# A change to a kernel

A Trainium2 kernel in raw Bass. Each change is traced through the code before it is run; then its result is given, and at the end why.

## The inputs

From the reference program:

~~~python
kernel_name = 'mk_flamingo_gated_d1_seqx_r8_b4b61e'
~~~

The reference program's inputs, by name, type and shape:

~~~text
x: float32 [16, 128, 128]
ctx_2048: float32 [16, 128, 256]
mask_BxS2_fk1: float32 [16, 128]
g_xattn: float32 [1]
g_ffn: float32 [1]
L0_xattn_W_src: float32 [256, 256]
L0_xattn_b_src: float32 [256]
L0_xattn_W_tgt: float32 [128, 128]
L0_xattn_b_tgt: float32 [128]
L0_xattn_W_out: float32 [128, 256]
L0_xattn_b_out: float32 [128]
L0_ffn_w1: float32 [8, 352, 128]
L0_ffn_w2: float32 [8, 128, 352]
L0_ffn_w3: float32 [8, 352, 128]
L0_ffn_new_w1: float32 [1, 352, 128]
L0_ffn_new_w2: float32 [1, 128, 352]
L0_ffn_new_w3: float32 [1, 352, 128]
L0_ffn_gate_weight: float32 [8, 128]
L0_ffn_new_gate_weight: float32 [1, 128]
L0_ffn_gate_bias: float32 [1]
~~~

## The kernel

This version passes the check below. Parts that the changes do not touch are left out, as marked.

~~~python
from contextlib import ExitStack
import concourse.bass as bass
from concourse import mybir
ALU = mybir.AluOpType
ACT = mybir.ActivationFunctionType
AX = mybir.AxisListType
F32 = mybir.dt.float32
BF16 = mybir.dt.bfloat16
I32 = mybir.dt.int32
F32R = mybir.dt.float32r
P = 128
NB = 16
D = 128
FC = 2
H, HD = 8, 16
HP = 32
UN = 4
NG = NB // UN
GT = UN * P
NE, HID = 9, 352
CH = [0, 128, 224]
NC = len(CH)
KH_POOL, KH_DVE = 1, 2
HH, RH = H // 2, P // 2
NT = 2 * NB + NE - 1
TR = 8
PARTS = [slice(0, 4), slice(4, 8), slice(8, 12), slice(12, 14), slice(14, 16)]
RW = D + 2
SUMMED, BY_PE = 2, (1, 2, 3)
C_ID, C_WEIGHT = D, D + 1
CAP = NB * P + P
EARLY = (TR, TR)
TILES = EARLY + (NT - sum(EARLY),)
PACK, SHIFT = TR // 2, NE
NOWHERE = 1 << 20
SCALE = HD ** -0.5
MASKED = -1.0e30
LN_EPS = 1e-5
TOP_EPS = 1e-20
KNEE = 8.0
FLOOR = -88.72
STRETCH = 1024.0
SWITCH = 3
FIRST = {"ident": P, "head_rows": HH, "gates": 2, "b_key": 1, "b_qry": 1, "b_val": D}
CONSTS = {"mask_t": NB, "b_res": D, "rows_below": P, "experts": NE, "first_rows": NE, "first_ids": 2 * UN, "nowhere": 1, "gate_b": NE, "rows_of": P, "blocks": NB}
ROW_CONSTS = {"first_tiles": NE, "experts_upto": NE * NE, "tiles": NT, "digits": NT}
ROUNDER = 1.5 * 2.0 ** 23
NCTX, WARM = 3, 24
def build(nc, x, ctxT, mask, first, consts, row_consts, w_srcT, w_tgtT, w_outT, w13T, w2T, gateT, x_rows, y_rows, out):
    with ExitStack() as ctx:
        def sb(name, shape, dt=F32):
            return ctx.enter_context(nc.sbuf_tensor(name, shape, dt))
        def ps(name, shape):
            return ctx.enter_context(nc.psum_tensor(name, shape, F32))
        def sem(name):
            return ctx.enter_context(nc.semaphore(name))
# ... lines 57 to 77 left out
        qT = sb("qT", [P, (NB + 1) * P])
        vals, factors = sb("vals", [P, NB, H, HD + 1]), sb("factors", [P, NB, HD + 1])
        v_cur = sb("v_cur", [P, UN, H, HP])
        less, probs = sb("less", [P, 2, H]), sb("probs", [P, 2, H, P])
# ... lines 82 to 86 left out
        GZ = UN * NE
        z, logits, sigs = sb("z", [P, GZ]), sb("logits", [P, GZ + 1]), sb("sigs", [P, GZ + 1])
        over = sb("over", [P, GZ])
        key = sb("key", [P, UN, NE])
        top, top_at = sb("top", [P, UN, 8]), sb("top_at", [P, UN, 8], mybir.dt.uint32)
        choices, chosen_of = sb("choices", [P, 2, UN, NE]), sb("chosen_of", [P, 2, UN, NE])
        slots_of = sb("slots_of", [P, 2, UN, NE])
        both = sb("both", [P, UN, NE], BF16)
        total, sel_sig = sb("total", [P, UN]), sb("sel_sig", [P, 2, UN])
        placed = sb("placed", [P, 2, UN + 1, NE])
        rows_below, ones = sb("rows_below", [P, P], BF16), sb("ones", [P, P], BF16)
        slot_f, slot = sb("slot_f", [P, 2, UN]), sb("slot", [P, 2, 2, UN], I32)
        stage = sb("stage", [P, 2, 2, UN, RW])
        in_tiles, tile_count, tiles_of = sb("in_tiles", [1, NE]), sb("tile_count", [1, NE]), sb("tiles_of", [1, NE])
        upto, end, jump = sb("upto", [1, NE, NE]), sb("end", [1, NE]), sb("jump", [1, NE])
        reach, step_of, used = sb("reach", [1, NE + 1]), sb("step_of", [1, NE]), sb("used", [1, NE + 1])
        jumped, row_f, row_of = sb("jumped", [1, NT, NE]), sb("row_f", [1, NT]), sb("row_of", [1, NT], I32)
        passed, expert_f = sb("passed", [1, NT, NE]), sb("expert_f", [1, NT])
        digits, packed_f = sb("digits", [1, NT]), sb("packed_f", [1, NT // PACK])
        experts_packed = sb("experts_packed", [1, NT // PACK + 1], I32)
        pads = sb("pads", [P, NE, RW])
        ids_in = sb("ids_in", [P, TR], I32)
        xg, xg_high, xg_low, ids, zero = sb("xg", [P, TR, RW]), sb("xg_high", [P, 2, P], F32R), sb("xg_low", [P, 2, P], F32R), sb("ids", [P, TR], I32), sb("zero", [P, 1], I32)
        flat = [t[:].rearrange("p a h t -> p (a h t)") for t in (probs, probsT)]
        gated, hid = (flat[0][:, i * 2 * HID:(i + 1) * 2 * HID].rearrange("p (r h) -> p r h", r=2) for i in range(2))
        hidT = flat[1][:, 0:2 * NC * P].rearrange("p (r c t) -> p r c t", r=2, c=NC)
        yt = flat[1][:, 2 * NC * P:2 * NC * P + TR * D].rearrange("p (r d) -> p r d", r=TR)
        kheads = sb("kheads", [P, HH, NB * P])
        ys = kheads[:].rearrange("p h t -> p (h t)")[:, 0:2 * NB * D].rearrange("p (b c d) -> p b c d", b=NB, c=2)
        chosen_rows = kheads[:].rearrange("p h t -> p (h t)")[:, 2 * NB * D:(2 + SUMMED) * NB * P].rearrange("p (s b t) -> p s b t", s=SUMMED, b=NB)
        token, apart = sb("token", [P, SUMMED]), sb("apart", [P, SUMMED, NB])
        w13_high, w13_low = sb("w13_high", [P, NE, 2, HID], F32R), sb("w13_low", [P, NE, 2, HID], F32R)
        with ExitStack() as projections:
            mask_b, ctx_r, xn1, xn1T, kT = (projections.enter_context(nc.sbuf_tensor(n, shape, F32)) for n, shape in (
                ("mask_b", [P, NB * P]), ("ctx_r", [P, NCTX, FC, GT]), ("xn1", [P, 2, UN, D]), ("xn1T", [P, 2, GT]), ("kT", [P, 2, GT])))
        w2 = sb("w2", [P, NE, NC, D])
        score_ps = ps("score_ps", [P, 2, H, P])
        pt_ps = ps("pt_ps", [P, 2, UN, P])
        ps_a, ps_b = ps("ps_a", [P, GT]), ps("ps_b", [P, GT])
        bank = [score_ps[:, i // 2, UN * (i % 2):UN * (i % 2) + UN, :] for i in range(4)]
        bank += [pt_ps[:, 0, :, :], pt_ps[:, 1, :, :]]
        bank = [b.rearrange("p a t -> p (a t)") for b in bank] + [ps_a[:, :], ps_b[:, :]]
        ld_src, ld_first, ld_rest, ld_tgt, ld_out, ld_gate, ld_row = (sem(n) for n in (
            "ld_src", "ld_first", "ld_rest", "ld_tgt", "ld_out", "ld_gate", "ld_row"))
        ones_set = sem("ones_set")
        ld_x = [sem(f"ld_x{n}") for n in range(NG)]
        ld_ctx, ld_msk = [sem(f"ld_ctx{n}") for n in range(NG)], [sem(f"ld_msk{n}") for n in range(NG)]
        ld_w2, st_pad = sem("ld_w2"), sem("st_pad")
        ld_w13 = [sem(f"ld_w13_{n}") for n in range(NE // 3)]
        st_rows = [sem(f"st_rows{n}") for n in range(UN)]
        ld_tile = [sem(f"ld_tile{n}") for n in range(TR)]
        st_last = [sem(f"st_last{n}") for n in range(UN)]
        st_y = [sem(f"st_y{n}") for n in range(TR)]
        ld_y = [sem(f"ld_y{n}") for n in range(len(PARTS))]
        x2_stored, x2_back, st_out = sem("x2_stored"), sem("x2_back"), sem("st_out")
        dve_chain, act_chain, pool_set, table_chain = sem("dve_chain"), sem("act_chain"), sem("pool_set"), sem("table_chain")
        scaled_w = sem("scaled_w")
        stats1, var1, rstd1, ln1 = sem("stats1"), sem("var1"), sem("rstd1"), sem("ln1")
        scale1 = sem("scale1")
        xn1_turned, xn1_copied = sem("xn1_turned"), sem("xn1_copied")
        v_mm, k_mm, q_mm, r_mm = sem("v_mm"), sem("k_mm"), sem("q_mm"), sem("r_mm")
        v_done, k_done, q_done, r_done = sem("v_done"), sem("k_done"), sem("q_done"), sem("r_done")
        kh_pool, kh_dve, kh_act, res_done, bias_set = sem("kh_pool"), sem("kh_dve"), sem("kh_act"), sem("res_done"), sem("bias_set")
        v_set, scores, lessened, prob = (sem(n) for n in ("v_set", "scores", "lessened", "prob"))
        pt_a, pt_b, pt_copied, pv, o_copied = sem("pt_a"), sem("pt_b"), sem("pt_copied"), sem("pv"), sem("o_copied")
        o_turned, rdened, normed, ul_turned, ul_copied = (sem(n) for n in ("o_turned", "rdened", "normed", "ul_turned", "ul_copied"))
        o_mm, x2_done, eps_added, var2, rstd2, ln2 = (sem(n) for n in (
            "o_mm", "x2_done", "eps_added", "var2", "rstd2", "ln2"))
        lg_mm, lg_kept, lg_ready, sig_exp, route_chain = (sem(n) for n in (
            "lg_mm", "lg_kept", "lg_ready", "sig_exp", "route_chain"))
        spaced = sem("spaced")
        ids_cast, ids_copied, kept, w_high, w_low = sem("ids_cast"), sem("ids_copied"), sem("kept"), sem("w_high"), sem("w_low")
        pad_set, chosen, ranked, ranks_kept, weighed, label_set, rows_known, table_set = (sem(n) for n in (
            "pad_set", "chosen", "ranked", "ranks_kept", "weighed", "label_set", "rows_known", "table_set"))
        x_turned, x_high, x_low, h1_mm, h3_mm, silu_done, hid_done = (sem(n) for n in (
            "x_turned", "x_high", "x_low", "h1_mm", "h3_mm", "silu_done", "hid_done"))
        hid_turned, hid_copied, y_mm, y_done, y_added = (sem(n) for n in ("hid_turned", "hid_copied", "y_mm", "y_done", "y_added"))
        last_copied, st_zero, token_known, row_chosen, summed, last_out, last_added = sem("last_copied"), sem("st_zero"), sem("token_known"), sem("row_chosen"), sem("summed"), sem("last_out"), sem("last_added")
        block = ctx.enter_context(nc.Block())
        def turns(step):
            for k in range(NB + 1):
                step(k, k % UN, k // UN)
        def routed(k, r, at):
            group, rest = divmod(k - at, UN)
            return group if r == at % UN and 0 <= group < NG else None
        def on(k, lag):
            return 0 <= k - lag < NB
        def after(b, n):
            return b >= n
        def tile_turns(step, between):
            for k in range(NT + 3):
                step(k, k % TR, k // TR)
                between(k)
        def has(k, lag):
            return 0 <= k - lag < NT
        def sum_bank(u):
            return bank[(2, 3, 6, 7)[u]]
        def in_switch(k):
            return k == SWITCH
        def is_last(t):
            return t == NT - 1
        @block.sync
        def _(sp):
            def load_x(n):
                sp.dma_start(xs[:, n * UN:(n + 1) * UN, :], x[:, n * UN:(n + 1) * UN, :]).then_inc(ld_x[n], 16)
            def load_ctx(j):
                cols = slice(j * GT, (j + 1) * GT)
                sp.dma_start(ctx_r[:, j % NCTX, :, :], ctxT[:, :, cols]).then_inc(ld_ctx[j], 16)
            def load_mask(j):
                cols = slice(j * GT, (j + 1) * GT)
                sp.dma_start(mask_b[:, cols], mask[cols].partition_broadcast(P)).then_inc(ld_msk[j], 16)
            def load_w13(n):
                sp.dma_start(w13_low[:, 3 * n:3 * n + 3].bitcast(F32), w13T[3 * n:3 * n + 3].rearrange("e p a b -> p e a b")).then_inc(ld_w13[n], 16)
# ... lines 200 to 219 left out
            sp.dma_start(x_rows[0:NE * CAP].rearrange("(p n r) w -> p n (r w)", p=P, r=NE),
                         pads[:].rearrange("p r w -> p (r w)").unsqueeze(1).to_broadcast([P, CAP // P, NE * RW])).then_inc(st_pad, 16)
            sp.wait_ge(scores, 2 * UN + 1)
            sp.dma_start(w2[:], w2T.rearrange("e p a b -> p e a b")).then_inc(ld_w2, 16)
            sp.dma_start(y_rows.rearrange("(p n) d -> p n d", p=P), pads[:, 0:1, 0:D].to_broadcast([P, 2 * NB, D])).then_inc(st_zero, 16)
            out_tok = out.rearrange("b t d -> (b t) d").rearrange("(p n) d -> p n d", p=P)
            AHEAD = 4
            for n in range(len(EARLY)):
                if n == 1:
                    sp.wait_ge(x2_done, NB * 2 - 1)
# ... lines 230 to 232 left out
                for p in range(UN):
                    sp.wait_ge(st_rows[p], (NG - len(EARLY) + n) * 32)
                for r in range(TR):
                    if n >= 1:
                        sp.wait_ge(ids_cast, (n - 1) * TR + r + 1)
                        sp.wait_ge(y_done, (n - 1) * TR + r + 1)
                    row = rows[r] if r < AHEAD else sp.value_load(row_of[0:1, n * TR + r:n * TR + r + 1], min_val=0, max_val=NE * CAP)
                    sp.dma_start(xg[:, r, :], x_rows[bass.ds(row, P), :]).then_inc(ld_tile[r], 16)
            sp.wait_ge(rows_known, len(TILES))
            for p in range(UN):
                sp.wait_ge(st_last[p], 32)
            for t in range(sum(EARLY), NT):
                sp.wait_ge(ids_cast, t + 1 - TR)
                sp.wait_ge(y_done, t + 1 - TR)
                row = sp.value_load(row_of[0:1, t:t + 1], min_val=0, max_val=NE * CAP)
                sp.dma_start(xg[:, t % TR, :], x_rows[bass.ds(row, P), :]).then_inc(ld_tile[t % TR], 16)
            sp.wait_ge(x2_stored, 16)
            sp.wait_ge(ln2, NB)
            sp.dma_start(xs[:], out_tok).then_inc(x2_back, 16)
            for r in range(TR):
                sp.wait_ge(st_y[r], (NT // TR - (1 if r >= TR - SUMMED else 0)) * 16)
            y_tok = y_rows.rearrange("(p n c) d -> p n c d", p=P, c=2)
            sp.wait_ge(x2_back, 16)
            for g, here in enumerate(PARTS):
                sp.dma_start(ys[:, here, :, :], y_tok[:, here, :, :]).then_inc(ld_y[g], 16)
            for g, here in enumerate(PARTS):
                sp.wait_ge(y_added, 2 * g + 2)
                sp.dma_start(out_tok[:, here, :], xs[:, here, :]).then_inc(st_out, 16)
            sp.wait_ge(st_out, 16 * len(PARTS))
        @block.scalar
        def _(act):
            act.dma_start(xs[:, 0:UN, :], x[:, 0:UN, :]).then_inc(ld_x[0], 16)
            act.dma_start(fst[:], first).then_inc(ld_first, 16)
            act.dma_start(w_out[:], w_outT).then_inc(ld_out, 16)
            act.dma_start(xs[:, UN:2 * UN, :], x[:, UN:2 * UN, :]).then_inc(ld_x[1], 16)
            act.dma_start(cst[:], consts).then_inc(ld_rest, 16)
            def norm(j):
                act.wait_ge(rstd1, j + 1)
                if j >= 2:
                    act.wait_ge(xn1_turned, j - 1)
                for b in range(UN):
                    at = j * UN + b
                    last = nc.scalar.activation(xn1[:, j % 2, b, :], xs[:, at, :], ACT.Identity, scale=rs1[:, at:at + 1], bias=off1[:, at:at + 1])
                last.then_inc(ln1, 1)
            def high(e):
                act.wait_ge(ld_w13[e // 3], 16)
                nc.scalar.copy(w13_high[:, e], w13_low[:, e].bitcast(F32)).then_inc(w_high, 1)
            norm(0)
            def scale_out():
                act.wait_ge(ld_out, 16)
                nc.scalar.activation(tgates[:], gates[:], ACT.Tanh).then_inc(act_chain, 1)
                act.wait_ge(act_chain, 1)
                nc.scalar.activation(w_outg[:], w_out[:], ACT.Copy, scale=tgates[:, 0:1]).then_inc(scaled_w, 1)
            def scale_bias():
                act.wait_ge(ld_rest, 16)
                nc.scalar.activation(b_resg[:], b_res[:], ACT.Copy, scale=tgates[:, 0:1]).then_inc(scaled_w, 1)
            act.wait_ge(ld_first, 16)
            for j in range(NG):
# ... lines 291 to 298 left out
                for h in range(KH_DVE, HH):
                    last = nc.scalar.activation(kheads[:, h, j * GT:(j + 1) * GT], kT[:, j % 2, :], ACT.Copy,
                                                scale=head_rows[:, h:h + 1])
                last.then_inc(kh_act, 1)
                if j == 0:
# ... lines 304 to 306 left out
            def exps(k, r, half):
                act.wait_ge(lessened, 2 * k + half + 1)
                if after(k, 2):
                    act.wait_ge(pt_b, k - 1)
                for h in range(half * UN, (half + 1) * UN):
                    last = nc.scalar.activation(probs[:, r % 2, h, :], score_ps[:, r % 2, h, :], ACT.Exp,
                                                bias=less[:, r % 2, h:h + 1])
                last.then_inc(prob, 1)
            def step(k, r, i):
# ... lines 316 to 335 left out
                if k < 2:
                    high(7 + k)
                if routed(k, r, 6) is not None:
                    sigmoid_exps(routed(k, r, 6))
            def sigmoid_exps(g):
                act.wait_ge(lg_ready, g + 1)
                if g >= 1:
                    act.wait_ge(weighed, g)
                nc.scalar.activation(sigs[:], logits[:], ACT.Exp, scale=-1.0).then_inc(sig_exp, 1)
            def turned_back(k):
                act.wait_ge(ul_turned, k - 1)
                if k >= 4:
                    act.wait_ge(o_mm, min(k - 3, NB))
                low, high = 0 if on(k, 2) else 1, 2 if on(k, 3) else 1
                nc.scalar.copy(ulT[:, k % 2, low:high, :], ps_b[:, low * P:high * P].rearrange("p (a t) -> p a t", a=high - low)).then_inc(ul_copied, 1)
            turns(step)
            nc.scalar.preload_act_table(ACT.Silu)
            turned_back(NB + 1)
            def tile(k, r, i):
                if has(k, 0) and not in_switch(k):
                    act.wait_ge(x_turned, k + 1)
                    if k >= 2:
                        act.wait_ge(h3_mm, k - 1)
                    nc.scalar.copy(xg_high[:, r % 2, :], bank[6][:, 0:P]).then_inc(x_high, 1)
                if has(k, 1):
                    t, q = k - 1, (r - 1) % 2
                    act.wait_ge(h1_mm, t + 1)
                    if t >= 2:
                        act.wait_ge(hid_done, t - 1)
                    nc.scalar.activation(gated[:, q, :], bank[q][:, 0:HID], ACT.Silu).then_inc(silu_done, 1)
                if k == SWITCH - 1:
                    turned_back(NB + 2)
                if has(k, 3) and not in_switch(k):
                    t, place = k - 3, (r - 3) % TR
                    turn = i if r >= 3 else i - 1
                    act.wait_ge(y_mm, t + 1)
                    if t >= TR:
                        act.wait_ge(st_y[place], turn * 16)
                    nc.scalar.activation(yt[:, place, :], bank[1 if is_last(t) else 5][:, 0:D], ACT.Copy, scale=xg[:, place, C_WEIGHT:C_WEIGHT + 1]).then_inc(y_done, 1)
                if has(k, 2) and not is_last(k - 2) and not in_switch(k):
                    t, q = k - 2, r % 2
                    act.wait_ge(hid_turned, t + 1)
                    if t >= 2:
                        act.wait_ge(y_mm, t - 1)
                    nc.scalar.copy(hidT[:, q, :, :], bank[4][:, 0:NC * P].rearrange("p (c t) -> p c t", c=NC)).then_inc(hid_copied, 1)
            def between(k):
                if k == SWITCH - 1:
                    nc.scalar.preload_act_table(ACT.Exp)
                    sigmoid_exps(NG - 1)
                    nc.scalar.preload_act_table(ACT.Silu)
            tile_turns(tile, between)
            for u in range(BY_PE[0]):
                act.wait_ge(summed, u + 1)
                nc.scalar.copy(chosen_rows[:, 0, u * UN:(u + 1) * UN, :], sum_bank(u).rearrange("p (b d) -> p b d", b=UN)).then_inc(last_out, 1)
        @block.gpsimd
        def _(pool):
            nc.gpsimd.memset(ones[:], 1.0).then_inc(ones_set, 1)
            nc.gpsimd.memset(minus_half[:], -0.5)
            nc.gpsimd.memset(minus_one[:], -1.0)
            nc.gpsimd.memset(share[:], 1.0 / RH)
            nc.gpsimd.memset(zero[:], 0)
            nc.gpsimd.memset(vals[:, :, :, HD:HD + 1], 1.0)
            nc.gpsimd.memset(pads[:], 0.0).then_inc(pad_set, 1)
            pool.wait_ge(pad_set, 1)
            nc.gpsimd.memset(v_cur[:], 0.0).then_inc(pool_set, 1)
            pool.wait_ge(pool_set, 1)
            def rstd(j):
                here = slice(j * UN, (j + 1) * UN)
                pool.wait_ge(var1, j + 1)
                nc.gpsimd.tensor_tensor(rs1[:, here], ve1[:, here], minus_half[:], ALU.pow).then_inc(scale1, 1)
                nc.gpsimd.tensor_tensor(less1[:, here], mv1[:, here, 0], minus_one[:], ALU.mult).then_inc(scale1, 1)
                pool.wait_ge(scale1, 2 * j + 2)
                nc.gpsimd.tensor_tensor(off1[:, here], less1[:, here], rs1[:, here], ALU.mult).then_inc(rstd1, 1)
            rstd(0)
            pool.wait_ge(ld_first, 16)
            pool.wait_ge(ld_rest, 16)
            nc.gpsimd.tensor_copy(pads[:, :, C_ID], part["nowhere"].to_broadcast([P, NE])).then_inc(pad_set, 1)
            rstd(1)
            pool.wait_ge(scaled_w, 2)
            for j in range(NG):
                pool.wait_ge(k_done, j + 2)
                for h in range(KH_POOL):
                    last = nc.gpsimd.tensor_tensor(kheads[:, h, j * GT:(j + 1) * GT], kT[:, j % 2, :],
                                                   head_rows[:, h:h + 1].to_broadcast([P, GT]), ALU.mult)
                last.then_inc(kh_pool, 1)
# ... lines 421 to 423 left out
                here = xs[:, j * UN:(j + 1) * UN, :]
                nc.gpsimd.tensor_tensor(here, here, b_resg[:].unsqueeze(1).to_broadcast([P, UN, D]), ALU.add).then_inc(res_done, 1)
            def step(k, r, i):
                if on(k, 0):
                    if after(k, UN):
                        pool.wait_ge(pv, k - UN + 1)
                    nc.gpsimd.tensor_tensor(v_cur[:, r, :, 0:HD + 1], vals[:, k, :, :], factors[:, k:k + 1, :].to_broadcast([P, H, HD + 1]), ALU.mult).then_inc(v_set, 1)
                if on(k, 3):
                    rstd2_of(k - 3)
                for p in range(UN):
                    if routed(k, r, 2 * UN + 1 + p) is not None:
                        scatter(routed(k, r, 2 * UN + 1 + p), p, (0,))
                if on(k, 3):
                    keep(k - 3)
                for p in range(UN):
                    if routed(k, r, 2 * UN + 1 + p) is not None:
                        scatter(routed(k, r, 2 * UN + 1 + p), p, (1,))
            def keep(b):
                par, place = b // UN % 2, b % UN
                pool.wait_ge(ln2, b + 1)
                nc.gpsimd.tensor_copy(stage[:, par, 1, place, 0:D], stage[:, par, 0, place, 0:D]).then_inc(kept, 1)
            def rstd2_of(b):
                q = b % 2
                pool.wait_ge(var2, b + 1)
                nc.gpsimd.tensor_scalar(ve2[:, q:q + 1], mv2[:, q, 1:2], LN_EPS, None, ALU.add).then_inc(eps_added, 1)
                pool.wait_ge(eps_added, b + 1)
                nc.gpsimd.tensor_tensor(rs2[:, q:q + 1], ve2[:, q:q + 1], minus_half[:, 0:1], ALU.pow).then_inc(rstd2, 1)
            spaces = [0]
            def space(n):
                if spaces[0]:
                    pool.wait_ge(spaced, spaces[0])
                nc.gpsimd.memset(spare[:, 0:n], 0.0).then_inc(spaced, 1)
                spaces[0] += 1
                pool.wait_ge(spaced, spaces[0])
            def short_space():
                third = spaces[0] % 3
                if spaces[0] >= 3:
                    pool.wait_ge(spaced, spaces[0] - 2)
                nc.gpsimd.memset(spare[:, third * D:(third + 1) * D], 0.0).then_inc(spaced, 1)
                spaces[0] += 1
            def scatter(g, p, copies=(0, 1)):
                par = g % 2
                pool.wait_ge(label_set, g + 1)
                if g == 0 and p == 0:
                    pool.wait_ge(st_pad, 2 * 16)
                pool.wait_ge(kept, g * UN + p + 1)
                for c in copies:
                    if g >= NG - 2:
                        space(3 * D)
                    pool.indirect_dma_start(x_rows[:, :], bass.IndirectOffsetOnAxis(ap=slot[:, par, c, p:p + 1], axis=0), stage[:, par, c, p, :], None,
                                            bounds_check=last_slot, oob_is_err=False).then_inc(st_rows[p] if g < NG - 1 else st_last[p], 16)
            pool.wait_ge(v_done, NG + 1)
            pool.wait_ge(q_done, NG + 1)
            pool.wait_ge(bias_set, 2)
            last_slot = pool.to_reg(NE * CAP - 1)
            turns(step)
            last_row = pool.to_reg(2 * NB * P - 1)
            def tile(k, r):
                pool.wait_ge(ids_cast, k + 1)
                nc.gpsimd.tensor_tensor(ids[:, r:r + 1], ids_in[:, r:r + 1], zero[:], ALU.add).then_inc(ids_copied, 1)
                pool.wait_ge(ids_copied, k + 1)
                if k == 0:
                    pool.wait_ge(st_zero, 16)
                if k < 3 * TR:
                    short_space()
                pool.wait_ge(y_done, k + 1)
                pool.indirect_dma_start(y_rows[:, :], bass.IndirectOffsetOnAxis(ap=ids[:, r:r + 1], axis=0), yt[:, r, :], None,
                                        bounds_check=last_row, oob_is_err=False).then_inc(st_y[r], 16)
            rstd2_of(NB - 2)
            scatter(NG - 2, 0)
            keep(NB - 2)
            rstd2_of(NB - 1)
            scatter(NG - 2, 1)
            scatter(NG - 2, 2)
            keep(NB - 1)
            scatter(NG - 2, 3)
            for k in range(NT - SUMMED):
                tile(k, k % TR)
                if k == 1:
                    for p in range(UN):
                        scatter(NG - 1, p)
            pool.wait_ge(x2_back, 16)
            for u in range(BY_PE[0]):
                here = slice(u * UN, (u + 1) * UN)
                pool.wait_ge(last_out, u + 1)
                nc.gpsimd.tensor_tensor(xs[:, here, :], xs[:, here, :], chosen_rows[:, 0, here, :], ALU.add).then_inc(last_added, 1)
        @block.vector
        def _(dve):
            links = [0]
            def link(ins):
                links[0] += 1
                ins.then_inc(dve_chain, 1)
                dve.wait_ge(dve_chain, links[0])
# ... lines 517 to 530 left out
            def mask_bias(j):
                cols = slice(j * GT, (j + 1) * GT)
                nc.vector.tensor_scalar(bias_b[:, cols], mask_b[:, cols], 0.0, MASKED, ALU.is_equal, ALU.mult).then_inc(bias_set, 1)
            def from_consts():
# ... lines 535 to 540 left out
                nc.vector.memset(used[:], 0.0)
                nc.vector.memset(experts_packed[:, NT // PACK:], 0)
            stats(0)
            dve.wait_ge(ld_first, 16)
            def low(e):
                dve.wait_ge(w_high, e + 1)
                nc.vector.tensor_tensor(w13_low[:, e], w13_low[:, e].bitcast(F32), w13_high[:, e].bitcast(F32), ALU.subtract).then_inc(w_low, 1)
            def spread(j):
                dve.wait_ge(k_done, j + 2)
                for h in range(KH_POOL, KH_DVE):
                    last = nc.vector.tensor_scalar(kheads[:, h, j * GT:(j + 1) * GT], kT[:, j % 2, :], head_rows[:, h:h + 1], None, ALU.mult)
                last.then_inc(kh_dve, 1)
# ... lines 553 to 580 left out
            LINKS = {"clamp": 1, "keys": 4, "choose": 3, "weigh": 4, "place": 2}
            def route_link(g, stage_name, ins):
                route_links[stage_name] = route_links.get(stage_name, 0) + 1
                before = sum(n for name, n in LINKS.items() if list(LINKS).index(name) < list(LINKS).index(stage_name))
                ins.then_inc(route_chain, 1)
                dve.wait_ge(route_chain, g * sum(LINKS.values()) + before + route_links[stage_name])
            def clamp(g):
                route_links.clear()
                dve.wait_ge(lg_kept, g + 1)
                nc.vector.tensor_scalar(logits[:, 0:GZ], z[:], FLOOR, None, ALU.max).then_inc(lg_ready, 1)
                route_link(g, "clamp", nc.vector.tensor_scalar(key[:].rearrange("p b e -> p (b e)"), z[:], FLOOR, KNEE, ALU.max, ALU.min))
                assert route_links["clamp"] == LINKS["clamp"]
            def add_one(g):
                route_links.clear()
                dve.wait_ge(sig_exp, g + 1)
                route_link(g, "keys", nc.vector.tensor_scalar(sigs[:], sigs[:], 1.0, None, ALU.add))
                route_link(g, "keys", nc.vector.reciprocal(sigs[:], sigs[:]))
            def above_knee(g):
                knee = sigs[:, GZ:GZ + 1]
                route_link(g, "keys", nc.vector.tensor_scalar(over[:], sigs[:, 0:GZ], knee, knee, ALU.max, ALU.subtract))
                flat_key = key[:].rearrange("p b e -> p (b e)")
                route_link(g, "keys", nc.vector.scalar_tensor_tensor(flat_key, over[:], STRETCH, flat_key, ALU.mult, ALU.add))
                assert route_links["keys"] == LINKS["keys"]
            def make_keys(g):
                add_one(g)
                above_knee(g)
            def find_top(g):
                route_links.clear()
                for b in range(UN):
                    last = nc.vector.max(top[:, b, :], key[:, b, :])
                route_link(g, "choose", last)
                for b in range(UN):
                    last = nc.vector.max_index(top_at[:, b, :], top[:, b, :], key[:, b, :])
                route_link(g, "choose", last)
# ... lines 615 to 622 left out
            def choose(g):
                find_top(g)
                mark_top(g)
            def of_choices(v):
                return v.unsqueeze(1).to_broadcast([P, 2, GZ])
# ... lines 628 to 642 left out
            def place_rows(g):
                route_links.clear()
                dve.wait_ge(ranks_kept, g + 1)
                ranked_row = placed[:, g % 2, 0:UN, :].rearrange("p b e -> p (b e)")
                route_link(g, "place", nc.vector.tensor_tensor(flat_slots, flat_choices, of_choices(ranked_row), ALU.mult))
                route_link(g, "place", nc.vector.tensor_reduce(slot_f[:], slots_of[:], AX.X, ALU.add))
                assert route_links["place"] == LINKS["place"]
            def label_rows(g):
                nc.vector.tensor_copy(slot[:, g % 2], slot_f[:]).then_inc(label_set, 1)
            def maxima(k, r, half):
                here = slice(half * UN, (half + 1) * UN)
                dve.wait_ge(scores, 2 * k + half + 1)
                nc.vector.tensor_reduce(less[:, r % 2, here], score_ps[:, r % 2, here, :], AX.X, ALU.max, negate=True).then_inc(lessened, 1)
# ... lines 656 to 664 left out
            def norm2(b):
                q, par, place = b % 2, b // UN % 2, b % UN
                dve.wait_ge(rstd2, b + 1)
                if b >= 2 * UN:
                    dve.wait_ge(st_rows[place], (b // UN - 1) * 32)
                nc.vector.scalar_tensor_tensor(stage[:, par, 0, place, 0:D], xs[:, b, :], mv2[:, q, 0:1], rs2[:, q:q + 1].to_broadcast([P, D]),
                                               ALU.subtract, ALU.mult).then_inc(ln2, 1)
            def logits_of(g):
                dve.wait_ge(lg_mm, g * UN + UN)
                nc.vector.tensor_tensor(z[:].rearrange("p (b e) -> p b e", b=UN), ps_b[:, 3 * P:3 * P + GZ].rearrange("p (b e) -> p b e", b=UN),
                                        gate_bb[:].unsqueeze(1).to_broadcast([P, UN, NE]), ALU.add).then_inc(lg_kept, 1)
            def keep_ranks(g):
                dve.wait_ge(ranked, g + 1)
                nc.vector.tensor_tensor(placed[:, g % 2], ps_b[:, 3 * P + GZ:3 * P + 2 * GZ + NE].rearrange("p (b e) -> p b e", e=NE),
                                        placed[:, (g + 1) % 2, UN:UN + 1, :].to_broadcast([P, UN + 1, NE]), ALU.add).then_inc(ranks_kept, 1)
# ... lines 680 to 725 left out
            def table_link(ins):
                table_links[0] += 1
                ins.then_inc(table_chain, 1)
                dve.wait_ge(table_chain, table_links[0])
            def table_span(n):
                return TILES[n], slice(0, TILES[n]), [1, TILES[n], NE]
            def table_counts(n):
                count_tiles(n)
                pass_tiles(n)
# ... lines 735 to 762 left out
            def table_used(n):
                tiles, first, by_expert = table_span(n)
                table_link(nc.vector.tensor_scalar(reach[:, 1:NE + 1], end[:], float(tiles), None, ALU.min))
                if n:
                    table_link(nc.vector.tensor_tensor(step_of[:], reach[:, 1:NE + 1], reach[:, 0:NE], ALU.subtract))
                    table_link(nc.vector.tensor_tensor(used[:, 0:NE], used[:, 0:NE], step_of[:], ALU.add))
                else:
                    table_link(nc.vector.tensor_tensor(used[:, 0:NE], reach[:, 1:NE + 1], reach[:, 0:NE], ALU.subtract))
            turns(step)
            unturn(NB - 1, 1)
            norm2(NB - 2)
            table_used(0)
            table_counts(1)
            def tokens_of_last():
                for t in range(NT - SUMMED, NT):
                    dve.wait_ge(ld_tile[t % TR], (t // TR + 1) * 16)
                nc.vector.tensor_scalar(token[:], xg[:, TR - SUMMED:TR, C_ID], 0.5, -0.25, ALU.mult, ALU.add).then_inc(token_known, 1)
                dve.wait_ge(token_known, 1)
                nc.vector.tensor_scalar(token[:], token[:], ROUNDER, ROUNDER, ALU.add, ALU.subtract).then_inc(token_known, 1)
                dve.wait_ge(token_known, 2)
                nc.vector.tensor_tensor(apart[:], token[:].unsqueeze(2).to_broadcast([P, SUMMED, NB]), part["blocks"].unsqueeze(1).to_broadcast([P, SUMMED, NB]),
                                        ALU.subtract).then_inc(token_known, 1)
                dve.wait_ge(token_known, 3)
            def choose_rows(u, n):
                here = slice(u * UN, (u + 1) * UN)
                nc.vector.tensor_tensor(chosen_rows[:, n, here], part["rows_of"].unsqueeze(1).to_broadcast([P, UN, P]),
                                        apart[:, n, here].unsqueeze(2).to_broadcast([P, UN, P]), ALU.is_equal).then_inc(row_chosen, 1)
            def cast_ids(t, place, turn):
                dve.wait_ge(ld_tile[place], turn * 16 + 16)
                if t >= TR:
                    dve.wait_ge(st_y[place], turn * 16)
                nc.vector.tensor_copy(ids_in[:, place:place + 1], xg[:, place, C_ID:C_ID + 1]).then_inc(ids_cast, 1)
            def high_in_switch(k, r):
                dve.wait_ge(x_turned, k + 1)
                dve.wait_ge(h3_mm, k - 1)
                nc.vector.tensor_copy(xg_high[:, r % 2, :], bank[6][:, 0:P]).then_inc(x_high, 1)
            def result_in_switch(t):
                dve.wait_ge(y_mm, t + 1)
                nc.vector.tensor_scalar(yt[:, t, :], bank[5][:, 0:D], xg[:, t, C_WEIGHT:C_WEIGHT + 1], None, ALU.mult).then_inc(y_done, 1)
            def turned_in_switch(t):
                dve.wait_ge(hid_turned, t + 1)
                nc.vector.tensor_copy(hidT[:, t % 2, :, :], bank[4][:, 0:NC * P].rearrange("p (c t) -> p c t", c=NC)).then_inc(hid_copied, 1)
            def within(k):
                if k == SWITCH:
                    table_rows(1)
                    result_in_switch(k - 3)
                    turned_in_switch(k - 2)
                    add_one(NG - 1)
                if k == 4:
                    above_knee(NG - 1)
# ... lines 813 to 820 left out
            def tile(k, r, i):
                if in_switch(k):
                    high_in_switch(k, r)
                if has(k, 0):
                    dve.wait_ge(x_high, k + 1)
                    if k >= 2:
                        dve.wait_ge(h3_mm, k - 1)
                    nc.vector.tensor_tensor(xg_low[:, r % 2, :], bank[6][:, 0:P], xg_high[:, r % 2, :].bitcast(F32), ALU.subtract).then_inc(x_low, 1)
                within(k)
                if has(k, 1):
                    t, q = k - 1, (r - 1) % 2
                    dve.wait_ge(silu_done, t + 1)
                    dve.wait_ge(h3_mm, t + 1)
                    if t >= 2:
                        dve.wait_ge(hid_turned, t - 1)
                    nc.vector.tensor_tensor(hid[:, q, :], gated[:, q, :], bank[2 + q][:, 0:HID], ALU.mult).then_inc(hid_done, 1)
                if has(k, 3):
                    t, place = k - 3, (r - 3) % TR
                    turn = i if r >= 3 else i - 1
                    if t < NT - SUMMED:
                        cast_ids(t, place, turn)
                if is_last(k - 1):
                    tokens_of_last()
                    dve.wait_ge(hid_turned, NT)
                    dve.wait_ge(y_mm, NT - 2)
                    nc.vector.tensor_copy(hidT[:, (NT - 1) % 2, :, :], bank[0][:, 0:NC * P].rearrange("p (c t) -> p c t", c=NC)).then_inc(last_copied, 1)
            def between(k):
                if k == 0:
# ... lines 849 to 882 left out
        def _(pe):
# ... lines 884 to 896 left out
            def keys(j):
                pe.wait_ge(k_done, j + 1)
                for f in range(FC):
                    last = nc.tensor.matmul(bank[1], w_src[:, f, 0:D], ctx_r[:, j % NCTX, f, :], start=(f == 0), stop=(f == FC - 1))
                last.then_inc(k_mm, 1)
# ... lines 902 to 909 left out
            def queries_and_rest(j):
# ... lines 911 to 914 left out
                pe.wait_ge(q_done, j + 1)
                nc.tensor.matmul(bank[2], w_tgt[:], xn1T[:, r, :], start=True, stop=True).then_inc(q_mm, 1)
                pe.wait_ge(scaled_w, 1)
                pe.wait_ge(r_done, j + 1)
# ... lines 919 to 932 left out
            def score_products(k, r, pair, half):
                rows, heads = slice(half * RH, (half + 1) * RH), slice(2 * pair, 2 * pair + 2)
                nc.tensor.matmul(score_ps[:, r % 2, half * HH + 2 * pair:half * HH + 2 * pair + 2, :], qT[rows, k * P:(k + 1) * P],
                                 kheads[rows, heads, k * P:(k + 1) * P], start=(pair == 0), stop=False, tile_position=(half * RH, 0),
                                 skip_group_check=True)
            def score_bias(k, r, half):
                rows = slice(half * RH, (half + 1) * RH)
                nc.tensor.matmul(score_ps[:, r % 2, half * HH:(half + 1) * HH, :], share[rows, :],
                                 bias_b[rows, k * P:(k + 1) * P].unsqueeze(1).to_broadcast([RH, HH, P]),
                                 start=False, stop=True, tile_position=(half * RH, 0), skip_group_check=True).then_inc(scores, 1)
            def step(k, r, i):
                if k == 0:
# ... lines 945 to 973 left out
                if on(k, 1):
# ... lines 975 to 978 left out
                    for h in range(H):
                        pe.wait_ge(pt_copied, b * 2 + 1 + h // UN) if h % UN == 0 else None
                        row = HP * (h % UN)
                        last = nc.tensor.matmul(ps_a[row:row + HP, (h // UN) * P:(h // UN + 1) * P], v_cur[:, place, h, :], probsT[:, q, h, :],
# ... lines 983 to 995 left out
            def keep_busy(free_bank, times):
                for n in range(times):
                    nc.tensor.matmul(bank[free_bank], ones[:], ones[:].unsqueeze(1).to_broadcast([P, UN, P]), start=True, stop=True)
# ... lines 999 to 1022 left out
            def gate_and_out(k):
                pe.wait_ge(ul_copied, k - 1)
                if on(k, 3):
                    at = 3 * P + (k - 3) % UN * NE
                    nc.tensor.matmul(ps_b[:, at:at + NE], ulT[:, k % 2, 1, :], gate_w[:], start=True, stop=True).then_inc(lg_mm, 1)
                if on(k, 2):
                    nc.tensor.matmul(ps_b[:, 2 * P:3 * P], ulT[:, k % 2, 0, :], w_outg[:, 1, :], start=True, stop=True).then_inc(o_mm, 1)
            pe.wait_ge(v_done, NG + 1)
            pe.wait_ge(k_done, NG + 1)
# ... lines 1032 to 1044 left out
            def unpack_next(i, n):
                if i * TR + n * PACK < NT:
                    pe.reg_load(late if n % 2 else early, experts_packed[0:1, bass.ds(i * 2 + n, 1)])
            def expert_of(t):
                if t not in unpacked:
                    pack = pe.snap(early if t % TR < PACK else late, min_val=0, max_val=SHIFT ** PACK - 1)
                    unpacked[t] = pe.snap(pack // SHIFT ** (t % PACK) % SHIFT)
                return unpacked[t]
            def hidden(dst, q, e, a):
                def of(w):
                    return w[:, bass.ds(e, 1), a, :].rearrange("p o h -> p (o h)")
                nc.tensor.matmul(dst[:, 0:HID], xg_low[:, q, :], of(w13_high), start=True, stop=False)
                nc.tensor.matmul(dst[:, 0:HID], xg_high[:, q, :], of(w13_low), start=False, stop=False)
                return nc.tensor.matmul(dst[:, 0:HID], xg_high[:, q, :], of(w13_high), start=False, stop=True)
            unpack_next(0, 0)
            def tile(k, r, i):
                if has(k, 0):
                    pe.wait_ge(ld_tile[r], i * 16 + 16)
                    if k >= 1:
                        pe.wait_ge(x_low, k)
                    nc.tensor.transpose(bank[6][:, 0:P], xg[:, r, 0:D], ident).then_inc(x_turned, 1)
                if in_switch(k):
                    gate_and_out(NB + 2)
                if has(k, 1):
                    t, q = k - 1, (r - 1) % 2
                    e = expert_of(k - 1)
                    pe.wait_ge(x_low, t + 1)
                    if t >= 2:
                        pe.wait_ge(hid_done, t - 1)
                    hidden(bank[q], q, e, 0).then_inc(h1_mm, 1)
                    hidden(bank[2 + q], q, e, 1).then_inc(h3_mm, 1)
                if has(k, 0):
                    if r % PACK == PACK - 1:
                        if r == TR - 1 and i < len(EARLY):
                            pe.wait_ge(table_set, i + 2)
                        unpack_next(i, r // PACK + 1)
                    expert_of(k)
                if k == SWITCH - 1:
                    turn_rows(NB + 2)
                if has(k, 3):
                    t3, q3 = k - 3, (r - 3) % 2
                    e3 = expert_of(k - 3)
                    into = bank[5]
                    if is_last(t3):
                        pe.wait_ge(last_copied, 1)
                        into = bank[1]
                    else:
                        pe.wait_ge(hid_copied, t3 + 1)
                        if t3 >= 1:
                            pe.wait_ge(y_done, t3)
                    for c in range(NC):
                        last = nc.tensor.matmul(into[:, 0:D], hidT[:, q3, c, :], w2[:, bass.ds(e3, 1), c, :].rearrange("p o d -> p (o d)"),
                                                start=(c == 0), stop=(c == NC - 1))
                    last.then_inc(y_mm, 1)
                if has(k, 2) and not is_last(k - 2):
                    t2, q2 = k - 2, r % 2
                    pe.wait_ge(hid_done, t2 + 1)
                    if t2 >= 1:
                        pe.wait_ge(hid_copied, t2)
                    for c, c0 in enumerate(CH):
                        last = nc.tensor.transpose(bank[4][:, c * P:(c + 1) * P], hid[:, q2, c0:c0 + P], ident)
                    last.then_inc(hid_turned, 1)
                if is_last(k - 1):
                    pe.wait_ge(hid_done, NT)
                    for c, c0 in enumerate(CH):
                        last = nc.tensor.transpose(bank[0][:, c * P:(c + 1) * P], hid[:, (NT - 1) % 2, c0:c0 + P], ident)
                    last.then_inc(hid_turned, 1)
            def between(k):
                if k == 0:
                    gate_and_out(NB + 1)
                if k == 5:
                    rank(NG - 1)
            tile_turns(tile, between)
            pe.wait_ge(ranks_kept, NG)
            pe.wait_ge(hid_done, NT)
            pe.wait_ge(y_done, NT)
            for u in range(NB // UN):
                if u == BY_PE[0]:
                    pe.wait_ge(x2_back, 16)
                pe.wait_ge(row_chosen, SUMMED * (u + 1))
                for b in range(UN):
                    here = sum_bank(u)[:, b * D:(b + 1) * D]
                    if u in BY_PE:
                        nc.tensor.matmul(here, ident, xs[:, u * UN + b, :], start=True, stop=False)
                    for n in range(SUMMED):
                        last = nc.tensor.matmul(here, chosen_rows[:, n, u * UN + b, :], yt[:, TR - SUMMED + n, :], start=(n == 0 and u not in BY_PE), stop=(n == SUMMED - 1))
                last.then_inc(summed, 1)
def kernel(x, ctx_2048, mask_BxS2_fk1, g_xattn, g_ffn, L0_xattn_W_src, L0_xattn_b_src, L0_xattn_W_tgt, L0_xattn_b_tgt,
           L0_xattn_W_out, L0_xattn_b_out, L0_ffn_w1, L0_ffn_w2, L0_ffn_w3, L0_ffn_new_w1, L0_ffn_new_w2, L0_ffn_new_w3,
           L0_ffn_gate_weight, L0_ffn_new_gate_weight, L0_ffn_gate_bias):
    import numpy as np
    import concourse.bacc as bacc
    from concourse.bass_utils import run_bass_kernel_spmd
    def split(a):
        return a.reshape(-1, P, a.shape[1]).transpose(1, 0, 2)
    ew1 = np.concatenate([L0_ffn_w1, L0_ffn_new_w1], axis=0)
    ew2 = np.concatenate([L0_ffn_w2, L0_ffn_new_w2], axis=0)
    ew3 = np.concatenate([L0_ffn_w3, L0_ffn_new_w3], axis=0)
    w2_rows = np.zeros((NE, NC * P, D), np.float32)
    w2_rows[:, :2 * P] = ew2.transpose(0, 2, 1)[:, :2 * P]
    w2_rows[:, NC * P + 2 * P - HID:] = ew2.transpose(0, 2, 1)[:, 2 * P:]
    parts = {
        "ident": np.eye(P),
        "head_rows": (np.arange(P)[:, None] // HD % HH == np.arange(HH)) * SCALE,
        "experts": np.arange(NE),
        "first_tiles": ROUNDER + np.arange(NE) * (CAP // P),
        "experts_upto": (np.arange(NE)[None, :] <= np.arange(NE)[:, None]).reshape(-1),
        "tiles": np.arange(NT),
        "first_rows": np.arange(NE) * CAP,
        "first_ids": (np.arange(UN) * 2 * P + np.arange(2)[:, None]).reshape(1, -1) + np.arange(P)[:, None] * 2,
# ... lines 1155 to 1164 left out
        "digits": np.tile(float(SHIFT) ** np.arange(PACK), NT // PACK),
        "rows_below": np.arange(P)[:, None] < np.arange(P)[None, :],
    }
    first, consts = (np.concatenate([np.broadcast_to(parts[n], (P, w)) for n, w in widths.items()], axis=1).astype(np.float32)
                     for widths in (FIRST, CONSTS))
    row_consts = np.concatenate([parts[n] for n in ROW_CONSTS]).astype(np.float32).reshape(1, -1)
    arrays = {
# ... lines 1172 to 1179 left out
        "w_outT": split(np.asarray(L0_xattn_W_out).T),
        "w13T": np.stack([ew1.transpose(0, 2, 1), ew3.transpose(0, 2, 1)], axis=2),
        "w2T": w2_rows.reshape(NE, NC, P, D).transpose(0, 2, 1, 3),
        "gateT": np.concatenate([L0_ffn_gate_weight, L0_ffn_new_gate_weight], axis=0).T,
# ... lines 1184 to 1186 left out
    args = [nc.dram_tensor(k, v.shape, mybir.dt.from_np(v.dtype), kind="ExternalInput").ap() for k, v in arrays.items()]
    out = nc.dram_tensor("out_0", (NB, P, D), F32, kind="ExternalOutput").ap()
    x_rows = nc.dram_tensor("x_rows", (NE * CAP + P, RW), F32).ap()
    y_rows = nc.dram_tensor("y_rows", (2 * NB * P, D), F32).ap()
# ... lines 1191 to 1194 left out
~~~

## The check

Each version is built for the chip and then run in the instruction-level simulator with its race detector on. The run must end, and the outputs must be finite and agree with the reference within bounds. A version can fail by a data race, a semaphore race, a deadlock, NaN or inf, wrong values, a read of memory that it has not written, or a refusal by the build. The simulator fills memory that was never written with NaN and refuses most reads of bytes that still belong to an earlier tile.

## Change 1, to the kernel above

~~~diff
--- before.py
+++ after.py
@@ -23,7 +23,7 @@
 KH_POOL, KH_DVE = 1, 2
 HH, RH = H // 2, P // 2
 NT = 2 * NB + NE - 1
-TR = 8
+TR, YR = 8, 16
 PARTS = [slice(0, 4), slice(4, 8), slice(8, 12), slice(12, 14), slice(14, 16)]
 RW = D + 2
 SUMMED, BY_PE = 2, (1, 2, 3)
@@ -105,12 +105,12 @@
         digits, packed_f = sb("digits", [1, NT]), sb("packed_f", [1, NT // PACK])
         experts_packed = sb("experts_packed", [1, NT // PACK + 1], I32)
         pads = sb("pads", [P, NE, RW])
-        ids_in = sb("ids_in", [P, TR], I32)
-        xg, xg_high, xg_low, ids, zero = sb("xg", [P, TR, RW]), sb("xg_high", [P, 2, P], F32R), sb("xg_low", [P, 2, P], F32R), sb("ids", [P, TR], I32), sb("zero", [P, 1], I32)
+        ids_in = sb("ids_in", [P, YR], I32)
+        xg, xg_high, xg_low, ids, zero = sb("xg", [P, TR, RW]), sb("xg_high", [P, 2, P], F32R), sb("xg_low", [P, 2, P], F32R), sb("ids", [P, YR], I32), sb("zero", [P, 1], I32)
         flat = [t[:].rearrange("p a h t -> p (a h t)") for t in (probs, probsT)]
         gated, hid = (flat[0][:, i * 2 * HID:(i + 1) * 2 * HID].rearrange("p (r h) -> p r h", r=2) for i in range(2))
         hidT = flat[1][:, 0:2 * NC * P].rearrange("p (r c t) -> p r c t", r=2, c=NC)
-        yt = flat[1][:, 2 * NC * P:2 * NC * P + TR * D].rearrange("p (r d) -> p r d", r=TR)
+        yt = vals[:].rearrange("p b h d -> p (b h d)")[:, 0:YR * D].rearrange("p (r d) -> p r d", r=YR)
         kheads = sb("kheads", [P, HH, NB * P])
         ys = kheads[:].rearrange("p h t -> p (h t)")[:, 0:2 * NB * D].rearrange("p (b c d) -> p b c d", b=NB, c=2)
         chosen_rows = kheads[:].rearrange("p h t -> p (h t)")[:, 2 * NB * D:(2 + SUMMED) * NB * P].rearrange("p (s b t) -> p s b t", s=SUMMED, b=NB)
@@ -136,7 +136,7 @@
         st_rows = [sem(f"st_rows{n}") for n in range(UN)]
         ld_tile = [sem(f"ld_tile{n}") for n in range(TR)]
         st_last = [sem(f"st_last{n}") for n in range(UN)]
-        st_y = [sem(f"st_y{n}") for n in range(TR)]
+        st_y = [sem(f"st_y{n}") for n in range(YR)]
         ld_y = [sem(f"ld_y{n}") for n in range(len(PARTS))]
         x2_stored, x2_back, st_out = sem("x2_stored"), sem("x2_back"), sem("st_out")
         dve_chain, act_chain, pool_set, table_chain = sem("dve_chain"), sem("act_chain"), sem("pool_set"), sem("table_chain")
@@ -249,8 +249,8 @@
             sp.wait_ge(x2_stored, 16)
             sp.wait_ge(ln2, NB)
             sp.dma_start(xs[:], out_tok).then_inc(x2_back, 16)
-            for r in range(TR):
-                sp.wait_ge(st_y[r], (NT // TR - (1 if r >= TR - SUMMED else 0)) * 16)
+            for place in range(YR):
+                sp.wait_ge(st_y[place], len(range(place, NT - SUMMED, YR)) * 16)
             y_tok = y_rows.rearrange("(p n c) d -> p n c d", p=P, c=2)
             sp.wait_ge(x2_back, 16)
             for g, here in enumerate(PARTS):
@@ -369,9 +369,9 @@
                     t, place = k - 3, (r - 3) % TR
                     turn = i if r >= 3 else i - 1
                     act.wait_ge(y_mm, t + 1)
-                    if t >= TR:
-                        act.wait_ge(st_y[place], turn * 16)
-                    nc.scalar.activation(yt[:, place, :], bank[1 if is_last(t) else 5][:, 0:D], ACT.Copy, scale=xg[:, place, C_WEIGHT:C_WEIGHT + 1]).then_inc(y_done, 1)
+                    if t >= YR:
+                        act.wait_ge(st_y[t % YR], t // YR * 16)
+                    nc.scalar.activation(yt[:, t % YR, :], bank[1 if is_last(t) else 5][:, 0:D], ACT.Copy, scale=xg[:, place, C_WEIGHT:C_WEIGHT + 1]).then_inc(y_done, 1)
                 if has(k, 2) and not is_last(k - 2) and not in_switch(k):
                     t, q = k - 2, r % 2
                     act.wait_ge(hid_turned, t + 1)
@@ -479,16 +479,19 @@
             turns(step)
             last_row = pool.to_reg(2 * NB * P - 1)
             def tile(k, r):
+                s = k % YR
                 pool.wait_ge(ids_cast, k + 1)
-                nc.gpsimd.tensor_tensor(ids[:, r:r + 1], ids_in[:, r:r + 1], zero[:], ALU.add).then_inc(ids_copied, 1)
+                if k >= YR:
+                    pool.wait_ge(st_y[s], k // YR * 16)
+                nc.gpsimd.tensor_tensor(ids[:, s:s + 1], ids_in[:, s:s + 1], zero[:], ALU.add).then_inc(ids_copied, 1)
                 pool.wait_ge(ids_copied, k + 1)
                 if k == 0:
                     pool.wait_ge(st_zero, 16)
                 if k < 3 * TR:
                     short_space()
                 pool.wait_ge(y_done, k + 1)
-                pool.indirect_dma_start(y_rows[:, :], bass.IndirectOffsetOnAxis(ap=ids[:, r:r + 1], axis=0), yt[:, r, :], None,
-                                        bounds_check=last_row, oob_is_err=False).then_inc(st_y[r], 16)
+                pool.indirect_dma_start(y_rows[:, :], bass.IndirectOffsetOnAxis(ap=ids[:, s:s + 1], axis=0), yt[:, s, :], None,
+                                        bounds_check=last_row, oob_is_err=False).then_inc(st_y[s], 16)
             rstd2_of(NB - 2)
             scatter(NG - 2, 0)
             keep(NB - 2)
@@ -789,9 +792,9 @@
                                         apart[:, n, here].unsqueeze(2).to_broadcast([P, UN, P]), ALU.is_equal).then_inc(row_chosen, 1)
             def cast_ids(t, place, turn):
                 dve.wait_ge(ld_tile[place], turn * 16 + 16)
-                if t >= TR:
-                    dve.wait_ge(st_y[place], turn * 16)
-                nc.vector.tensor_copy(ids_in[:, place:place + 1], xg[:, place, C_ID:C_ID + 1]).then_inc(ids_cast, 1)
+                if t >= YR:
+                    dve.wait_ge(ids_copied, t + 1 - YR)
+                nc.vector.tensor_copy(ids_in[:, t % YR:t % YR + 1], xg[:, place, C_ID:C_ID + 1]).then_inc(ids_cast, 1)
             def high_in_switch(k, r):
                 dve.wait_ge(x_turned, k + 1)
                 dve.wait_ge(h3_mm, k - 1)
@@ -1127,7 +1130,7 @@
                     if u in BY_PE:
                         nc.tensor.matmul(here, ident, xs[:, u * UN + b, :], start=True, stop=False)
                     for n in range(SUMMED):
-                        last = nc.tensor.matmul(here, chosen_rows[:, n, u * UN + b, :], yt[:, TR - SUMMED + n, :], start=(n == 0 and u not in BY_PE), stop=(n == SUMMED - 1))
+                        last = nc.tensor.matmul(here, chosen_rows[:, n, u * UN + b, :], yt[:, (NT - SUMMED + n) % YR, :], start=(n == 0 and u not in BY_PE), stop=(n == SUMMED - 1))
                 last.then_inc(summed, 1)
 def kernel(x, ctx_2048, mask_BxS2_fk1, g_xattn, g_ffn, L0_xattn_W_src, L0_xattn_b_src, L0_xattn_W_tgt, L0_xattn_b_tgt,
            L0_xattn_W_out, L0_xattn_b_out, L0_ffn_w1, L0_ffn_w2, L0_ffn_w3, L0_ffn_new_w1, L0_ffn_new_w2, L0_ffn_new_w3,
~~~

### Trace

1. The hunks, in order.
- Constants: `YR = 16` is added beside `TR = 8`.
- `ids_in` and `ids` grow from `[P, 8]` to `[P, 16]` int32.
- `yt` moves from the tail of `flat[1]` (probsT) to the first `YR * D` floats of `vals`, with 16 slots.
- `st_y` becomes 16 semaphores.
- SP's final waits use `len(range(place, NT - SUMMED, YR)) * 16`.
- ACT: `yt[:, t % YR, :]`, with a wait on `st_y[t % YR]` for `t >= YR`.
- Pool `tile`: slot `s = k % YR`, a new wait on `st_y[s]`, and the scatter uses `ids[:, s]` and `yt[:, s]`.
- DVE `cast_ids`: the wait on `st_y[place]` goes, a wait on `ids_copied` comes in, and the slot is `t % YR`.
- PE: the last sums read `yt[:, (NT - SUMMED + n) % YR, :]`.

2. Sizes. `NT = 2*16 + 9 - 1 = 40`. `vals` is `[P, 16, 8, 17]`, which is 2176 floats per partition. `yt` needs 16*128 = 2048, so the slice fits. The rearrangement `"p b h d -> p (b h d)"` covers a whole contiguous tensor, and each slot starts at a multiple of 512 bytes from its base. SBUF growth is 2*8*4 = 64 bytes of tiles. The printed semaphores come to roughly 150 with the eight new ones; the Trainium skill's overview gives 256 per NeuronCore. Space closes here.

3. Does a write to `yt` hit `vals` while attention still reads it? The printed reader is Pool: `v_cur[:, r, ...] = vals[:, k] * factors`, `.then_inc(v_set, 1)`, last at k = 15. The first write to `yt` is tile 0 at turn k = 3, by DVE in `result_in_switch(0)`, after `dve.wait_ge(y_mm, 1)`. `y_mm` 1 comes from PE, in the tile phase. PE issued the `pv` products from `v_cur` for block 15 in `turns(step)` before that. The wait on `v_set` there is in a part left out (before the loop over h). Those products read `v_cur` block 15, the result of the read in question, so they need it complete. Completion of `v_set` 16 therefore precedes `y_mm` 1. ACT's first write, tile 1, waits `y_mm` 2 on the same chain.

4. Could something fill `vals` late? The ones column is a Pool memset at the start. The projections that fill the rest end with `v_done`, and Pool waits `v_done, NG + 1` before `turns(step)`. `values` is left out, but its writes precede the block loop through that wait. No printed line of the expert phase names `vals`, and `factors` is a separate tensor. The alias is closed by order of phases.

5. Does anything still use the old place in `flat[1]`? `hidT` keeps its columns 0 to 2*3*128. The old tail is simply unused after attention. Slots 0 to 15 of `yt` are each written before being read: the scatter of tile k waits `y_done, k + 1`.

6. Reuse of a `yt` slot by ACT. Tiles 0 to 15 write fresh slots with no wait. Tile 16 waits `st_y[0] >= 16`, the scatter of tile 0. Tile 31 waits `st_y[15] >= 16`. Tile 32 waits `st_y[0] >= 32`, scatters 0 and 16. Tiles 38 and 39 use slots 6 and 7 and wait for 32: scatters 6, 22 and 7, 23. All of these are issued, since Pool runs k up to 37. The count is exact, and the indirect DMA's read of `yt` is finished at full increment, which is what the Trainium skill's DMA page asks for.

7. Can two scatters in flight fill one `st_y[s]`? Scatter 16 on slot 0 is issued after Pool's `wait_ge(st_y[0], 16)`, and also after `y_done` 17, which itself follows ACT's wait for 16. So scatter 0 has landed in full and ACT's wait has been met before the next increment. The same holds at 32. No wait can be met by a mixture.

8. Is `ids` overwritten under a running DMA? In the earlier code the DVE wait on `st_y` before the cast protected it. That wait is removed, so what replaces it? Pool now runs `if k >= YR: pool.wait_ge(st_y[s], k // YR * 16)` directly before writing `ids[:, s]`. k = 16 gives 16, k = 32 gives 32, k = 37 gives 32 on slot 5. For k = 0 to 15 the columns are fresh. Pool's own read by the DMA is preceded by `wait_ge(ids_copied, k + 1)`, so the cores' writes are complete.

9. Is `ids_in` overwritten before Pool copied it? DVE at t = 16 waits `ids_copied >= 1`, the copy of tile 0 from column 0. At t = 24 it waits 9, at t = 37 it waits 22, the copy of tile 21 from column 5. All match `t - YR`. Pool in turn waits `ids_cast, k + 1`. `ids_copied` is incremented by Pool alone and each increment is awaited before the next tile's copy, so the value identifies the tile.

10. Did the removed DVE wait protect anything else, such as `xg`? SP reloads `xg[:, t % TR]` after `ids_cast, t + 1 - TR` and `y_done, t + 1 - TR`. These cover the read of C_ID and the weight read. The scatter reads only `yt` and `ids`, never `xg`. The `xg` ring stays at 8 and its indices `place` are kept in ACT and `cast_ids`. Nothing there leaned on `st_y`.

11. Mixed writers of `y_done`: DVE for tile 0, ACT for the rest. PE runs tile 1's products after `y_done` 1, so ACT's increment comes later. DVE writes `yt[:, t, :]` with t = 0, equal to `t % YR`.

12. Deadlock? DVE at t = 18 needs `ids_copied` 3, so Pool must have passed the `scatter(NG - 1, p)` calls that sit after tile 1. Those need `label_set` 4, whose line in `within` or `between` is not printed. However, SP loads tiles 16 onward only after `st_last[p] >= 32`, so tile 18 cannot be cast before those scatters anyway. Likewise `ids_copied` 1 and 2 for t = 16 and 17 come from Pool tiles 0 and 1, which precede them. ACT at t = 16 needs scatter 0, earlier still. Pool's `st_y` wait concerns a DMA already issued. There is no cycle.

13. SP's end waits. `range(place, 38, 16)` has 3 members for places 0 to 5 (the last are 32 to 37) and 2 for places 6 to 15. The sum is 18 + 20 = 38, all scatters. `ys` is then loaded from complete `y_rows`. More scatters may be in flight together, up to 16, but each of a token's two rows has its own id and padding rows carry `NOWHERE`, dropped by `bounds_check`. Their target rows stay disjoint.

14. PE's final sums: (38 + n) % 16 = 6, 7, exactly where tiles 38 and 39 lie. `pe.wait_ge(y_done, NT)` covers both, no later tile reuses them, and `chosen_rows[:, n]` follows tokens from `xg` slots 6 and 7, in the same order.

15. Weighing. The riskiest new access is the write of `yt` slot 0 over `vals`; `dve.wait_ge(y_mm, t + 1)` behind the attention products closes it. The removed DVE wait is replaced by Pool's `st_y[s]` wait and DVE's `ids_copied` wait with exact counts. No fault was found, so the version is expected to pass.

Verdict before the run: it passes the check (chance of passing: 91 in 100).

### Result

The version passed the check. It also gave the right result on a Trainium2 chip.

## Why change 1 passed

A near version failed with a semaphore race:

~~~text
SemaphoreRace: Activation (I-1411) waits for semaphore $143 st_y2 >= 16, which can be met by Pool (I-1981) (incremented it to 16) and also by Pool (I-2037) (incremented it to 32): on hardware the wait may pass after either.
~~~

From that version to this one:

~~~diff
--- before.py
+++ after.py
@@ -137,5 +137,5 @@
         ld_tile = [sem(f"ld_tile{n}") for n in range(TR)]
         st_last = [sem(f"st_last{n}") for n in range(UN)]
-        st_y = [sem(f"st_y{n}") for n in range(TR)]
+        st_y = [sem(f"st_y{n}") for n in range(YR)]
         ld_y = [sem(f"ld_y{n}") for n in range(len(PARTS))]
         x2_stored, x2_back, st_out = sem("x2_stored"), sem("x2_back"), sem("st_out")
@@ -250,6 +250,6 @@
             sp.wait_ge(ln2, NB)
             sp.dma_start(xs[:], out_tok).then_inc(x2_back, 16)
-            for r in range(TR):
-                sp.wait_ge(st_y[r], (NT // TR - (1 if r >= TR - SUMMED else 0)) * 16)
+            for place in range(YR):
+                sp.wait_ge(st_y[place], len(range(place, NT - SUMMED, YR)) * 16)
             y_tok = y_rows.rearrange("(p n c) d -> p n c d", p=P, c=2)
             sp.wait_ge(x2_back, 16)
@@ -371,5 +371,5 @@
                     act.wait_ge(y_mm, t + 1)
                     if t >= YR:
-                        act.wait_ge(st_y[place], (turn + 1 - YR // TR) * 16)
+                        act.wait_ge(st_y[t % YR], t // YR * 16)
                     nc.scalar.activation(yt[:, t % YR, :], bank[1 if is_last(t) else 5][:, 0:D], ACT.Copy, scale=xg[:, place, C_WEIGHT:C_WEIGHT + 1]).then_inc(y_done, 1)
                 if has(k, 2) and not is_last(k - 2) and not in_switch(k):
@@ -483,5 +483,5 @@
                 pool.wait_ge(ids_cast, k + 1)
                 if k >= YR:
-                    pool.wait_ge(st_y[r], (k // TR + 1 - YR // TR) * 16)
+                    pool.wait_ge(st_y[s], k // YR * 16)
                 nc.gpsimd.tensor_tensor(ids[:, s:s + 1], ids_in[:, s:s + 1], zero[:], ALU.add).then_inc(ids_copied, 1)
                 pool.wait_ge(ids_copied, k + 1)
@@ -492,5 +492,5 @@
                 pool.wait_ge(y_done, k + 1)
                 pool.indirect_dma_start(y_rows[:, :], bass.IndirectOffsetOnAxis(ap=ids[:, s:s + 1], axis=0), yt[:, s, :], None,
-                                        bounds_check=last_row, oob_is_err=False).then_inc(st_y[r], 16)
+                                        bounds_check=last_row, oob_is_err=False).then_inc(st_y[s], 16)
             rstd2_of(NB - 2)
             scatter(NG - 2, 0)
~~~

The easiest place to break is the count guarding reuse of a `yt` slot. With 16 slots, `yt` lets the scatters of tiles k and k + 8 be in flight together, since nothing makes Pool wait on `st_y` before k = 16. The near version kept eight semaphores.

There, ACT at t = 18 had place 2 and turn 2, so it waited for `(2 + 1 - 2) * 16 = 16` on `st_y2`. Scatter 2 raises that semaphore to 16 and scatter 10 to 32. Scatter 10 needs `y_done` 11, which comes before ACT's t = 18 write, and nothing holds it behind the wait. These are likely the two Pool instructions in the message, I-1981 and I-2037.

The rule comes from the message: an increment that a wait did not count, and that could also meet it in a counted one's place, must be ordered after that wait, or after the increments that the wait counted; here scatter 10 is ordered after neither. The Trainium skill's DMA page gives the hardware reason: two DMAs in flight on one semaphore can fill the count between them before the first has landed, and it asks for one semaphore per in-flight slot.

The passing version follows that with `.then_inc(st_y[s], 16)` and `act.wait_ge(st_y[t % YR], t // YR * 16)`. The next increment of `st_y[2]` after scatter 2 is scatter 18. It waits for `y_done` 19, which ACT raises only after its own wait.

The trace in hindsight. The forecast was right. Step 7 decided it: the second scatter on a slot's semaphore follows both Pool's wait and, through `y_done`, ACT's wait. Steps 8 and 9 correctly replace the removed DVE wait. The recounts agree: 18 + 20 = 38 scatters, slots 6 and 7 for tiles 38 and 39, `ids_copied` 22 for tile 37. Steps 3 and 4 rest partly on left-out lines (PE's wait on `v_set` and `values`), and step 12 on the unprinted call of `label_rows`. The passing run supports the order of phases and the absence of a deadlock in the simulator; the chip run gave the right result as well.

To carry over. When a ring fed by asynchronous DMAs is deepened, check that its completion semaphores are deepened and indexed with it, and that each semaphore's next increment cannot be issued until every wait on the previous count has passed, or until the increments which that count covers have landed.
